# A change to a kernel

A Trainium2 kernel in raw Bass. Each change is traced through the code before it is run; then its result is given, and at the end why.

## The inputs

The reference program's inputs, by name, type and shape:

~~~text
L0_attn_x: float32 [8, 256, 128]
L0_attn_W_in: float32 [552, 128]
L0_attn_W_dt: float32 [256, 8]
L0_attn_b_dt: float32 [256]
L0_attn_A_log: float32 [256, 16]
L0_attn_D: float32 [256]
L0_attn_conv_w: float32 [256, 1, 4]
L0_attn_conv_b: float32 [256]
L0_attn_W_out: float32 [128, 256]
L0_attn_ln_g: float32 [128]
L0_attn_ln_b: float32 [128]
L0_ffn_Wq: float32 [128, 128]
L0_ffn_routers: float32 [255, 128]
L0_ffn_leaf_keys: float32 [256, 128]
L0_ffn_leaf_values: float32 [256, 128]
L0_ffn_Wout_w: float32 [128, 128]
L0_ffn_Wout_b: float32 [128]
L1_attn_Wq: float32 [4, 128, 128]
L1_attn_Wk: float32 [4, 128, 128]
L1_attn_Wv: float32 [4, 128, 128]
L1_attn_Wg: float32 [4, 128, 128]
L1_attn_Wo: float32 [4, 128, 128]
L1_attn_W1: float32 [4, 128, 256]
L1_attn_W2: float32 [4, 256, 128]
L1_attn_ln_scale: float32 [128]
L1_attn_ln_bias: float32 [128]
L1_attn_gn_scale: float32 [4, 128]
L1_attn_gn_bias: float32 [4, 128]
L1_ffn_Wg: float32 [128, 8]
L1_ffn_bg: float32 [8]
L1_ffn_W1: float32 [8, 128, 128]
L1_ffn_b1: float32 [8, 128]
L1_ffn_W2: float32 [8, 128, 128]
L1_ffn_b2: float32 [8, 128]
~~~

## The kernel

This version passes the check below. Parts that the changes do not touch are left out, as marked.

~~~python
from contextlib import ExitStack
import numpy as np
import concourse.bass as bass
from concourse import mybir
F32 = mybir.dt.float32
BF16 = mybir.dt.bfloat16
ALU = mybir.AluOpType
ACT = mybir.ActivationFunctionType
AX = mybir.AxisListType.X
P = 128
D = 128
B, S = 8, 256
T = B * S // P
G = 4
GT = T // G
GC = GT * P
EPS = 1e-5
NSTATE = 16
STATE_PAIRS = NSTATE // 2
ROUNDS = 4 * STATE_PAIRS
HALVES = 2
TAPS = 4
# ... lines 23 to 27 left out
HEADS, DH = 8, 16
# ... lines 29 to 34 left out
    at, out = 0, {}
# ... lines 36 to 39 left out
WA, WA_W = offsets(("x", 256), ("z", 256), ("bc", 32), ("dtin", P), ("dtw", 256), ("tap", TAPS * 256),
                   ("out", 256), ("conv_b", 2), ("b_dt", 2), ("alog", 2 * NSTATE), ("dskip", 2),
                   ("ln_g", D), ("ln_b", D))
WB, WB_W = offsets(("q", D), ("routers", LEAVES), ("values", LEAVES), ("wout", D), ("bias", D))
WD, WD_W = offsets(("w1", EXPERTS * D), ("w2", EXPERTS * D), ("b1", EXPERTS), ("gate", EXPERTS),
                   ("bg", EXPERTS), ("b2", D))
WL, WL_W = offsets(("qk", 4 * P), ("v", P), ("g", P), ("wo", P), ("gn", 2 * P), ("w1", 2 * P), ("w2", 2 * P))
CS, CS_W = offsets(("ident", P), ("causal", CHUNK), ("same_head", P), ("parity", PARITY), ("pair", 2),
# ... lines 48 to 65 left out
    for row in range(P):
# ... lines 67 to 78 left out
        for part in range(3):
# ... lines 80 to 83 left out
        self.eng, self.sem, self.n, self.turns = eng, sem, 0, None
# ... lines 85 to 109 left out
        self.sem, self.per, self.primed = sem, per, primed
    def at(self, layer, g, k=None):
        turn, ahead = layer
# ... lines 113 to 124 left out
def layer_order():
    placed = sorted(((g + t) % G, g + t, what, k, g) for g in range(G) for t, what, k in SCHEDULE)
    return [(what, k, g, int(at < G)) for _, at, what, k, g in placed]
LAYER = layer_order()
# ... lines 129 to 133 left out
TREE_STEPS = {what for _, what in TREE_SCHEDULE}
OPENING = [(what, k, g, 0) for _, what, k, g in sorted(
    [(g + t, what, 0, g) for g in range(G) for t, what in TREE_SCHEDULE]
    + [(FIRST_STEPS_AT + FIRST_STEPS_SCALE * (g + t), what, k, g) for g in range(G) for t, what, k in SCHEDULE if g + t < G])]
POWERS = [(what, g) for what, _, g, _ in OPENING
           if what in ("t1", "g_stats", "b_stats", "t2_stats", "rx_stats", "stats1", "stats2", "var")]
POWER_OF = {(norm, g): G + 1 + POWERS.index((what, g)) for g in range(G) for what, norm in (
# ... lines 141 to 147 left out
LAST_TAILS = [(g + t, what, k, g) for g in range(G) for t, what, k in SCHEDULE if g + t >= G]
ENDING = [(what, k, g, 0) for _, what, k, g in sorted(
    LAST_TAILS + [(g + t, what, k, g) for g in range(G) for t, what, k in EXPERT_SCHEDULE])]
EXPERT_STEPS = {what for _, what, _ in EXPERT_SCHEDULE}
# ... lines 152 to 157 stand in the diff
            return ctx.enter_context(nc.sbuf_tensor(name, [P, width], dtype))
        def sem(name):
            return ctx.enter_context(nc.semaphore(name))
        X = sbuf("X", T * D)
        Wa, Wb, Wl, Wd = sbuf("Wa", WA_W), sbuf("Wb", WB_W), sbuf("Wl", WL_W), sbuf("Wd", WD_W)
        Cs = sbuf("Cs", CS_W)
        Sel = sbuf("Sel", 2 * NSTATE * P, BF16)
        st, mv = sbuf("st", T * 6), sbuf("mv", T * 2)
        ve, rs = sbuf("ve", T), sbuf("rs", T)
        shift = sbuf("shift", T)
# ... lines 168 to 172 left out
        ident = Cs[:, CS["ident"]]
        st3, mv3 = st[:].rearrange("p (t s) -> p t s", s=6), mv[:].rearrange("p (t s) -> p t s", s=2)
        X3 = X[:].rearrange("p (t d) -> p t d", d=D)
        psum = ctx.enter_context(nc.psum_tensor("psum", [P, 8 * GC], F32))
        bank = [psum[:, i * GC:(i + 1) * GC] for i in range(8)]
# ... lines 178 to 184 left out
        Xn = take(T * D)
        T1 = take(T * D)
        Z = take(HALVES * 2048).rearrange("p (h c) -> p h c", h=HALVES)
        tree_top = top[0]
        Xt = take(B * (S + TAPS - 1))
        Xt3 = Xt.rearrange("p (b s) -> p b s", b=B)
        U = take(HALVES * 2048).rearrange("p (h c) -> p h c", h=HALVES)
        Dt = take(HALVES * 2048).rearrange("p (h c) -> p h c", h=HALVES)
        Dtu = take(HALVES * 2048).rearrange("p (h c) -> p h c", h=HALVES)
        Da = take(HALVES * 1024).rearrange("p (h c) -> p h c", h=HALVES)
        Dbu = take(HALVES * 1024).rearrange("p (h c) -> p h c", h=HALVES)
# ... lines 196 to 204 stand in the diff
        Xn3 = Xn.rearrange("p (t d) -> p t d", d=D)
        top[0] = tree_top
        Bn, T2 = Xn, T1
        Bt = take(T * D)
        Gates = take(T * LEAVES).rearrange("p (t n) -> p t n", t=T)
        LpA = take(T * LEAVES).rearrange("p (t n) -> p t n", t=T)
        LpB = take(T * LEAVES).rearrange("p (t n) -> p t n", t=T)
        LpT = take(G * 2 * GC).rearrange("p (g h c) -> p g h c", g=G, h=2)
        Bn3, T23 = Bn.rearrange("p (t d) -> p t d", d=D), T2.rearrange("p (t d) -> p t d", d=D)
        top[0] = 0
        R, Hn, Ht = take(T * D), take(T * D), take(T * D)
        Kt = take(4 * (SEQ_CHUNKS - 1) * P).rearrange("p (b n) -> p b n", b=4)
        States = take(4 * (SEQ_CHUNKS - 1) * P).rearrange("p (b n) -> p b n", b=4)
        Th, Yt, Gyt = take(2 * GC), take(2 * GC), take(2 * GC)
        Ft = take(2 * 2 * GC)
        Sg = take(T * D)
        Att = take(CHUNKS * PAIR * CHUNK).rearrange("p (c n) -> p c n", n=PAIR * CHUNK)
        Yc, Ys = take(T * D), take(GC)
# ... lines 223 to 225 left out
        Qr, Kr = take(2 * GC), take(2 * GC)
        Tq = take(2 * 2 * GC).rearrange("p (a c) -> p a c", a=2)
        Tk = take(2 * 2 * GC).rearrange("p (a c) -> p a c", a=2)
# ... lines 229 to 233 left out
        lg, ex, oh, tmp = take(T * EXPERTS), take(T * EXPERTS), take(T * EXPERTS), take(T * EXPERTS)
        red = take(4 * T)
# ... lines 236 to 243 left out
        a_normed, a_turned, a_rows = sem("a_normed"), sem("a_turned"), sem("a_rows")
        conv_done, z_done, bc_done, dt_done = sem("conv_done"), sem("z_done"), sem("bc_done"), sem("dt_done")
        u_ready, z_ready, bc_hi, bc_rest, bc_mid, bc_lo, bc_ready = (
            sem("u_ready"), sem("z_ready"), sem("bc_hi"), sem("bc_rest"), sem("bc_mid"), sem("bc_lo"), sem("bc_ready"))
# ... lines 248 to 254 stand in the diff
        tree_w, tree_wc = sem("tree_w"), sem("tree_w_copied")
        b_normed, b_turned, b_rows_t, logits, gated, low_ready, leaves = (
            sem("b_normed"), sem("b_turned"), sem("b_rows_turned"), sem("logits"), sem("gated"), sem("low_ready"), sem("leaves"))
        lp_turned, lp_rows, b_proj, t2_ready, t2_normed, xb_ready = (
# ... lines 259 to 294 left out
        def group(g):
            return slice(g * GC, (g + 1) * GC)
        def tile(t):
            return slice(t * P, (t + 1) * P)
        def split_levels(eng, own, tiles, low, high):
            for level in range(low, high):
# ... lines 301 to 303 left out
                own.put(eng.tensor_tensor(right, now[:, tiles, 0:n], Gates[:, tiles, n - 1:2 * n - 1], ALU.mult))
                own.settle()
                ins = eng.tensor_tensor(left, now[:, tiles, 0:n], right, ALU.subtract)
                if level < high - 1:
# ... lines 308 to 313 stand in the diff
            x_tiles = x.rearrange("b (h p) d -> p (b h) d", p=P)
            for g in range(G):
                sync.dma_start(X3[:, g * GT:(g + 1) * GT, :], x_tiles[:, g * GT:(g + 1) * GT, :]).then_inc(x_in[g], 16)
                if g == 0:
                    sync.dma_start(ident, const[:, CS["ident"]]).then_inc(ident_in, 16)
                    sync.dma_start(Wa[:], wa).then_inc(wa_in, 16)
            sync.dma_start(Sel[:], sel).then_inc(sel_in, 16)
            rest = slice(CS["ident"].stop, CS_W)
# ... lines 322 to 325 left out
                     (slice(WL["w1"].start, WL["w2"].stop), ffn_in))
            gn_cols = [slice(WL["gn"].start + a * D, WL["gn"].start + (a + 1) * D) for a in range(2)]
            for cols, landed in parts:
                sync.dma_start(Wl[:, cols], wl[0, :, cols]).then_inc(landed, 16)
# ... lines 330 to 335 stand in the diff
                    sync.wait_ge(*done.at((layer, 0), G - 1))
                sync.dma_start(Wl[:, parts[0][0]], nxt[:, parts[0][0]]).then_inc(qkvg_in, 16)
                sync.wait_ge(*wo_done.at((layer, 0), G - 1))
                sync.dma_start(Wl[:, parts[1][0]], nxt[:, parts[1][0]]).then_inc(out_in, 16)
                for a, cols in enumerate(gn_cols):
# ... lines 341 to 349 left out
        def _(pool):
            own = Steps(pool, pol)
            norms = Counter()
            def rstd(g):
                pool.wait_ge(var_ready, norms.next())
                own.put(pool.tensor_tensor(ve[:, g * GT:(g + 1) * GT], mv3[:, g * GT:(g + 1) * GT, 1], eps[:, 0:GT], ALU.add))
# ... lines 356 to 358 left out
            def rstd_and_shift(g):
# ... lines 360 to 366 left out
                pool.tensor_tensor(shift[:, tiles], shift[:, tiles], rs[:, tiles], ALU.mult).then_inc(rstd_ready, 1)
# ... lines 368 to 371 left out
            pool.memset(Xt3[:, :, 0:TAPS - 1], 0.0).then_inc(pads, 1)
            for h in range(HALVES):
                pool.memset(Da[:, h].rearrange("p (b s) -> p b s", s=S)[:, :, 0:1], 0.0).then_inc(scanned, 1)
            pool.memset(Crows[:, 1], 0.0).then_inc(hc_ready, 4)
            pool.memset(scratch[:, 24:25], 0.0).then_inc(hc_used, 2)
            pool.memset(Bc[:, :], 0.0).then_inc(pads, 1)
            for i, event in enumerate(primed):
# ... lines 379 to 381 left out
            for k in range(TAPS):
                last = pool.tensor_tensor(Wk[:, k, :], Wa[:, WA["x"]],
                                          Wa[:, WA["tap"]].rearrange("p (k c) -> p k c", k=TAPS)[:, k, :], ALU.mult)
                if k < TAPS - 1:
                    own.put(last)
            last.then_inc(conv_w, 1)
            pool.wait_ge(ident_in, 16)
            for h in range(HALVES):
                pool.tensor_scalar(DiagD[:, tile(h)], ident, Wa[:, WA["dskip"]][:, h:h + 1], None,
                                   ALU.mult).then_inc(d_diag, 1)
            for g in range(G):
                rstd(g)
            for g in range(G):
                part = group(g % 2)
                for h in range(HALVES):
# ... lines 397 to 409 stand in the diff
                if what == "low_levels":
                    pool.wait_ge(gated, 2 * g + 2)
                    tiles = slice(g * GT, (g + 1) * GT)
                    one = ones[:, 0:GT].unsqueeze(2)
# ... lines 414 to 417 left out
                if (what, g) == ("low_levels", 0):
                    pool.wait_ge(hc_used, 2 * ROUNDS + 2)
                    pool.wait_ge(y_gated, HALVES * G)
# ... lines 421 to 425 left out
                if what == "o_norm":
                    pool.wait_ge(o_normed, g + 1)
                    pool.tensor_tensor(xg, xg, T13[:, g * GT:(g + 1) * GT, :], ALU.add).then_inc(xa_ready, 1)
                if what == "t2_norm":
                    pool.wait_ge(t2_normed, g + 1)
                    pool.tensor_tensor(xg, xg, T23[:, g * GT:(g + 1) * GT, :], ALU.add).then_inc(xb_ready, 1)
            def layer_steps(order, turn):
                for what, part, g, ahead in order:
                    layer = (turn, ahead)
                    half = slice(g % 2 * GC, (g % 2 + 1) * GC)
                    if what in ("stats1", "stats2"):
                        rstd(g)
                    if what == "spread":
# ... lines 439 to 441 left out
                        pool.tensor_tensor(dst[:, half], halves[:, 0, half], halves[:, 1, half], ALU.add).then_inc(summed.sem, 1)
# ... lines 443 to 457 left out
            for step in ENDING:
                what, part, g, _ = step
# ... lines 460 to 464 left out
                if what == "r_norm":
                    pool.wait_ge(r_normed, g + 1)
                    pool.tensor_tensor(xg, xg, Hn3[:, g * GT:(g + 1) * GT, :], ALU.add).then_inc(xc_ready, 1)
                if what == "t_norm":
                    pool.wait_ge(t3_normed, g + 1)
                    pool.tensor_tensor(xg, xg, T33[:, g * GT:(g + 1) * GT, :], ALU.add).then_inc(xd_ready, 1)
        @block.scalar
        def _(act):
            own = Steps(act, act_steps)
            act.wait_ge(wa_in, 16)
            own.put(act.activation(Aneg, Wa[:, WA["alog"]], ACT.Exp))
            own.settle()
            act.mul(Aneg, Aneg, -1.0).then_inc(a_neg, 1)
            act.wait_ge(pads, 2)
            def input_rows(g):
                act.wait_ge(a_turned, g + 1)
                act.copy(Xt3[:, 2 * g:2 * g + 2, TAPS - 1:], bank[g % 2].rearrange("p (b s) -> p b s", b=2)).then_inc(a_rows, 1)
            input_rows(0)
# ... lines 483 to 488 stand in the diff
                act.copy(Bc[32:64, group(g)], Mid[0:32, :]).then_inc(bc_ready, 1)
                if g + 1 < G:
                    input_rows(g + 1)
                act.preload_act_table_set("natural_log_exp_and_others")
                part = group(g % 2)
                for h in range(HALVES):
                    act.wait_ge(dtx_ready, 2 * g + h + 1)
                    own.put(act.activation(Hs[:, 1, h, part], Dt[:, h, group(g)], ACT.Abs))
                own.settle()
                for h in range(HALVES):
                    if g >= 2:
                        act.wait_ge(log_rest, 2 * (g - 2) + h + 1)
                    act.activation(Dbu[:, h, part], Hs[:, 1, h, part], ACT.Exp, scale=-1.0).then_inc(exp_ready, 1)
                for h in range(HALVES):
# ... lines 503 to 505 left out
                    act.activation(Hs[:, 0, h, part], Dbu[:, h, part], ACT.Ln, bias=1.0).then_inc(ln_ready, 1)
                for h in range(HALVES):
                    act.wait_ge(conv_done, 2 * g + h + 1)
                    act.activation(U[:, h, group(g)], bank[2 + h], ACT.Silu,
                                   bias=Wa[:, WA["conv_b"]][:, h:h + 1]).then_inc(u_ready, 1)
                for h in range(HALVES):
# ... lines 512 to 534 stand in the diff
                    ins = act.activation(dst3[:, t, :], src3[:, t, :], ACT.Identity, bias=shift[:, t:t + 1], scale=rs[:, t:t + 1])
                ins.then_inc(done, 1)
            def tree_step(what, g):
                if what == "o_norm":
# ... lines 539 to 545 left out
                if what == "b_turn":
                    act.wait_ge(b_turned, g + 1)
                    act.copy(Bt[:, group(g)], bank[g % 2]).then_inc(b_rows_t, 1)
# ... lines 549 to 552 left out
                if what == "lp":
                    for h in range(2):
                        act.wait_ge(lp_turned, 2 * g + h + 1)
                        act.copy(LpT[:, g, h, :], bank[4 + h]).then_inc(lp_rows, 1)
            act.wait_ge(lnc_in, 16)
            act.wait_ge(const_in, 16)
            def layer_steps(order, turn):
                for what, part, g, ahead in order:
                    layer = (turn, ahead)
                    half = slice(g % 2 * GC, (g % 2 + 1) * GC)
                    chunks = slice(g % 2 * CHUNKS, (g % 2 + 1) * CHUNKS)
                    if what == "turn1":
                        act.wait_ge(*c_turned.at(layer, g))
                        act.activation(Ht[:, group(g)], bank[0], ACT.Identity, bias=Lnc[:, 1:2],
                                       scale=Lnc[:, 0:1]).then_inc(hn_rows.sem, 1)
# ... lines 568 to 578 left out
                    if what == "gate":
                        act.wait_ge(*g_done.at(layer, g))
                        act.activation(Th[:, half], bank[FILLS[what][0][0]], ACT.Tanh, scale=0.5).then_inc(th_ready.sem, 1)
                    if what == "spread":
                        rows, copies, masks, done = ((Kr, Ka, "parity", k_spread), (Qr, Qp, "pair", q_spread))[part]
# ... lines 584 to 591 left out
                        ins.then_inc(done.sem, 1)
                    if what == "keys":
                        for b in range(2):
                            act.wait_ge(*k_turned.at(layer, g, b + 1))
                            act.copy(Kt[:, g % 2 * 2 + b, :], bank[FILLS[what][b][0]][:, 0:(SEQ_CHUNKS - 1) * P]).then_inc(k_tokens.sem, 1)
                    if what == "gather":
                        act.wait_ge(*added.at(layer, g))
                        act.copy(Yt[:, half], bank[6 + g % 2]).then_inc(yt_rows.sem, 1)
# ... lines 600 to 602 left out
                    if what == "out_turn":
# ... lines 604 to 606 left out
                        act.activation(Gyt[:, half], bank[0], ACT.Identity, bias=Gn[:, 1:2], scale=Gn[:, 0:1]).then_inc(gy_affine.sem, 1)
                    if what == "ffn_turn":
                        act.wait_ge(*f_turned.at(layer, g))
                        act.activation(Ht[:, group(g)], bank[0], ACT.Identity, bias=Lnc[:, 1:2],
                                       scale=Lnc[:, 0:1]).then_inc(f_rows.sem, 1)
# ... lines 612 to 627 left out
            for step in ENDING:
                what, part, g, _ = step
                if what not in EXPERT_STEPS:
                    layer_steps([step], LAYERS - 1)
                if what == "d_turn":
                    act.wait_ge(*d_turned.at(one, g))
                    act.copy(Dtr[:, group(g)], bank[FILLS[what][0][0]]).then_inc(d_rows.sem, 1)
                if what == "exps":
                    act.wait_ge(*shifted.at(one, g))
                    own_cols = slice(g * GT * EXPERTS, (g + 1) * GT * EXPERTS)
                    act.activation(ex[:, own_cols], lg[:, own_cols], ACT.Exp).then_inc(exps.sem, 1)
                if what == "oh_turn":
                    act.wait_ge(*oh_turned.at(one, g))
                    act.wait_ge(*added.at((LAYERS - 1, 0), G - 1))
                    act.copy(Oht[0:EXPERTS, group(g)], bank[FILLS[what][0][0]][0:EXPERTS, :]).then_inc(oh_rows.sem, 1)
                if what == "hidden":
                    n = HIDDEN.index((g, part))
                    act.wait_ge(hidden[g], part + 1)
                    if n >= HIDDEN_SLOTS:
                        before, e = HIDDEN[n - HIDDEN_SLOTS]
                        act.wait_ge(expert_out[before], e + 2)
# ... lines 649 to 653 left out
        def _(dve):
# ... lines 655 to 669 left out
            def normalise(dst3, src3, g, done):
                dve.wait_ge(rstd_ready, due.pop(g))
# ... lines 672 to 676 left out
                ins.then_inc(done, 1)
# ... lines 678 to 686 left out
            def step_size(g):
                part = group(g % 2)
                for h in range(HALVES):
# ... lines 690 to 692 left out
                    dve.tensor_scalar(Hc[:, h, part], Dbu[:, h, part], 1.0, -1.0, ALU.add, ALU.add).then_inc(rounded, 1)
# ... lines 694 to 698 left out
                for h in range(HALVES):
                    dve.wait_ge(log_rest, 2 * g + h + 1)
                    dve.tensor_tensor(Dt[:, h, group(g)], Dt[:, h, group(g)], Hc[:, h, part], ALU.add).then_inc(dt_ready, 1)
                for h in range(HALVES):
                    dve.wait_ge(dt_ready, 2 * g + h + 1)
                    dve.wait_ge(u_ready, 2 * g + h + 1)
                    dve.tensor_tensor(Dtu[:, h, group(g)], Dt[:, h, group(g)], U[:, h, group(g)], ALU.mult).then_inc(dtu_ready, 1)
            for g in range(G):
                for h in range(HALVES):
                    b_dt = Wa[:, WA["b_dt"]][:, h:h + 1]
                    dve.wait_ge(dt_done, 2 * g + h + 1)
                    dve.tensor_scalar(Dt[:, h, group(g)], bank[6 + h], b_dt, None, ALU.add).then_inc(dtx_ready, 1)
                dve.wait_ge(bc_hi, g + 1)
                if g:
                    dve.wait_ge(bc_lo, g)
                dve.tensor_tensor(Rest[0:32, :], bank[g % 2][0:32, :], Bc[0:32, group(g)], ALU.subtract).then_inc(bc_rest, 1)
                dve.wait_ge(bc_mid, g + 1)
                dve.tensor_tensor(Bc[64:96, group(g)], Rest[0:32, :], Mid[0:32, :], ALU.subtract).then_inc(bc_lo, 1)
# ... lines 717 to 720 left out
            own.put(dve.tensor_copy(Wrq, bank[7][:, 0:256]))
            dve.tensor_copy(Wlv, bank[7][:, 256:512]).then_inc(tree_wc, 1)
            dve.wait_ge(dtu_ready, 2 * G)
            def gate_rows(g, h):
# ... lines 725 to 750 stand in the diff
                tiles = slice(g * GT, (g + 1) * GT)
                if what == "t1":
                    dve.wait_ge(y_proj, g + 1)
                    dve.tensor_tensor(T1[:, group(g)], bank[4 + g % 2], Xn[:, group(g)], ALU.add).then_inc(t1_ready, 1)
                    dve.wait_ge(t1_ready, g + 1)
                    stats(T13, g)
                if what == "g_norm":
                    dve.wait_ge(rstd_ready, due.pop(g))
                    for t in range(g * GT, (g + 1) * GT):
                        own.put(dve.scalar_tensor_tensor(T13[:, t, :], T13[:, t, :], mv3[:, t, 0:1], Wa[:, WA["ln_g"]],
                                                         ALU.subtract, ALU.mult))
                    own.settle()
                    for t in range(g * GT, (g + 1) * GT):
                        ins = dve.scalar_tensor_tensor(T13[:, t, :], T13[:, t, :], rs[:, t:t + 1], Wa[:, WA["ln_b"]],
                                                       ALU.mult, ALU.add)
# ... lines 766 to 769 left out
                if what == "o_norm":
                    due.pop(g)
# ... lines 772 to 774 left out
                if what == "b_norm":
                    due.pop(g)
# ... lines 777 to 780 left out
                if what == "b_proj":
                    dve.wait_ge(b_proj, g + 1)
                    bias = Wb[:, WB["bias"]].unsqueeze(1).broadcast_to((P, GT, D))
                    dve.tensor_tensor(T23[:, tiles, :], bank[6 + g % 2].rearrange("p (t d) -> p t d", d=D),
                                      bias, ALU.add).then_inc(t2_ready, 1)
# ... lines 786 to 797 left out
            def layer_steps(order, turn):
                for what, part, g, ahead in order:
                    layer = (turn, ahead)
                    half = slice(g % 2 * GC, (g % 2 + 1) * GC)
# ... lines 802 to 807 left out
                    if what == "rotate":
                        for k in range(4):
# ... lines 810 to 814 left out
                            dve.tensor_tensor(dst, bank[FILLS[what][k][0]].rearrange("p (b s) -> p b s", b=2),
                                              table[:, k % 2:k % 2 + 1, :].broadcast_to((P, 2, S)), ALU.mult).then_inc(rotated.sem, 1)
                    if what == "gate":
                        dve.wait_ge(*th_ready.at(layer, g))
                        dve.scalar_tensor_tensor(Sg[:, group(g)], Th[:, half], 1.0, bank[FILLS[what][0][0]], ALU.add, ALU.mult).then_inc(sg_ready.sem, 1)
                    if what == "scores":
                        by_query = "p (c j q) -> p c j q"
                        mask = Cs[:, CS["causal"]].unsqueeze(1).unsqueeze(1).broadcast_to((P, SEQ_CHUNKS, 2, CHUNK))
                        for t in range(2):
# ... lines 824 to 827 left out
                            dve.tensor_tensor(att.rearrange("p c (j q) -> p c j q", q=CHUNK),
                                              bank[2 + t].rearrange(by_query, j=2, q=CHUNK), mask, ALU.mult).then_inc(masked.sem, 1)
                    if what == "states":
                        for b in range(2):
# ... lines 832 to 836 left out
                            dve.tensor_tensor(States[:, g % 2 * 2 + b, :].rearrange("p (c f) -> p c f", f=P),
                                              bank[FILLS[what][b][0]][:, 0:width].rearrange("p (c f) -> p c f", f=P),
                                              own_block, ALU.mult).then_inc(states.sem, 1)
                    if what == "heads":
# ... lines 841 to 845 left out
                        dve.tensor_tensor(Yc[:, group(g)].rearrange(as3, i=DH), bank[0].rearrange(as3, i=DH),
                                          mean.unsqueeze(2).broadcast_to((P, 32, DH)), ALU.subtract).then_inc(centred.sem, 1)
                    if what == "var":
# ... lines 849 to 851 left out
                        dve.tensor_scalar(var, var, 1.0 / DH, EPS, ALU.mult, ALU.add).then_inc(var_ready, 1)
# ... lines 853 to 892 left out
            for step in ENDING:
                what, part, g, _ = step
                tiles = slice(g * GT, (g + 1) * GT)
                lg3, ex3, oh3, tmp3 = (v.rearrange("p (t e) -> p t e", e=EXPERTS)[:, tiles, :] for v in (lg, ex, oh, tmp))
                most, total, best, first = (red[:, i * T + g * GT:i * T + (g + 1) * GT] for i in range(4))
# ... lines 898 to 915 left out
                if what == "choose":
# ... lines 917 to 924 left out
                    dve.tensor_tensor(oh3, tmp3, spread(first), ALU.is_equal).then_inc(chosen.sem, 1)
# ... lines 926 to 946 left out
        def _(pe):
# ... lines 948 to 958 left out
            pe.matmul(bank[7][:, 0:256], Wa[0:RANK, WA["dtin"]], Wa[0:RANK, WA["dtw"]], start=True, stop=True).then_inc(dt_w, 1)
# ... lines 960 to 968 left out
            for g in range(G):
                pe.wait_ge(a_rows, g + 1)
                seqs = slice(2 * g, 2 * g + 2)
                rows = Xt3[:, seqs, TAPS - 1:]
                for h in range(HALVES):
                    if g:
                        pe.wait_ge(dtx_ready, 2 * (g - 1) + h + 1)
                    pe.matmul(bank[6 + h], Wdt[:, tile(h)], rows, start=True, stop=True).then_inc(dt_done, 1)
                pe.matmul(bank[g % 2][0:32, :], Wa[:, WA["bc"]], rows, start=True, stop=True).then_inc(bc_done, 1)
# ... lines 978 to 981 left out
                for h in range(HALVES):
                    if g:
                        pe.wait_ge(u_ready, 2 * (g - 1) + h + 1)
                    for k in range(TAPS):
                        ins = pe.matmul(bank[2 + h], Wk[:, k, tile(h)], Xt3[:, seqs, k:k + S], start=k == 0, stop=k == TAPS - 1)
                    ins.then_inc(conv_done, 1)
                for h in range(HALVES):
                    if g:
# ... lines 990 to 995 stand in the diff
                ins = pe.matmul(bank[7][:, 256 + h * P:256 + (h + 1) * P], Wb[:, WB["values"]][:, tile(h)], Wb[:, WB["wout"]],
                                start=True, stop=True)
            ins.then_inc(tree_w, 1)
# ... lines 999 to 1008 stand in the diff
                pe.matmul(bank[h], DiagD[:, tile(h)], U[:, h, group(g)], start=True, stop=False, skip_group_check=True)
            def add_states(turn, h):
                pe.wait_ge(hc_ready, turn * 2 + (h + 5))
# ... lines 1012 to 1055 stand in the diff
                    if g >= 2:
                        pe.wait_ge(t1_ready, g - 1)
                    tokens(bank[4 + g % 2], [Z[:, h, group(g)] for h in range(HALVES)],
                           [Wa[:, WA["out"]][:, tile(h)] for h in range(HALVES)]).then_inc(y_proj, 1)
# ... lines 1060 to 1090 left out
            def claim(what, i, layer, g):
                b, reader, k = FILLS[what][i]
                for event, of, at_group, nth in held.get(b, ()):
                    pe.wait_ge(*event.at(of, at_group, nth))
# ... lines 1095 to 1098 left out
            def layer_steps(order, turn):
                for what, part, g, ahead in order:
                    layer = (turn, ahead)
                    half = slice(g % 2 * GC, (g % 2 + 1) * GC)
# ... lines 1103 to 1130 left out
                    if what == "scores":
# ... lines 1132 to 1134 left out
                        for c in range(SEQ_CHUNKS):
                            i = chunk0 + SEQ_CHUNKS * part + c
                            for t in range(2):
                                rows = slice(64 * t, 64 * (t + 1))
# ... lines 1139 to 1150 left out
                    if what == "mix":
                        pe.wait_ge(*yt_rows.at(layer, g - 2))
                        for b in range(2):
# ... lines 1154 to 1160 left out
                            for c in range(SEQ_CHUNKS):
                                for j in range(PAIR):
                                    rows = slice(2 * DH * j, 2 * DH * (j + 1))
# ... lines 1164 to 1205 left out
            with pe.Fori(0, LAYERS - 1) as layer:
                before, first = last_fills(LAYER, layer, -1), last_fills(OPENING, layer, 0)
# ... lines 1208 to 1213 left out
            for step in ENDING:
                what, part, g, _ = step
# ... lines 1216 to 1229 left out
                if what == "hidden":
                    n = HIDDEN.index((g, part))
                    if n >= 2:
                        before, e = HIDDEN[n - 2]
# ... lines 1234 to 1239 left out
                if what == "expert":
                    n = RESULTS.index((g, part))
                    dst = bank[6 + n % 2]
                    if n >= 2:
                        before, e = RESULTS[n - 2]
# ... lines 1245 to 1250 left out
                    else:
                        pe.wait_ge(h_ready[g], part)
                        slot = HIDDEN.index((g, part - 1)) % HIDDEN_SLOTS
# ... lines 1254 to 1303 left out
~~~

## The check

Each version is built for the chip and then run in the instruction-level simulator with its race detector on. The run must end, and the outputs must be finite and agree with the reference within bounds. A version can fail by a data race, a semaphore race, a deadlock, NaN or inf, wrong values, a read of memory that it has not written, or a refusal by the build. The simulator fills memory that was never written with NaN and refuses most reads of bytes that still belong to an earlier tile.

## Change 1, to the kernel above

~~~diff
--- before.py
+++ after.py
@@ -152,6 +152,23 @@
 HIDDEN = [(g, k) for what, k, g, _ in ENDING if what == "hidden"]
 RESULTS = [(g, k) for what, k, g, _ in ENDING if what == "expert"]
 HIDDEN_SLOTS = 4
+TURNED = [t for t in range(ROUNDS) if t % 2 == 1]
+FLIP_AHEAD = 6
+def fill_order():
+    fills = []
+    for q in range(2 * ROUNDS):
+        turn, h = divmod(q, 2)
+        g, place = divmod(turn + FLIP_AHEAD // 2, STATE_PAIRS)
+        if h == 0 and place == 0 and 0 < g < G:
+            fills.append(("flip", g, 0))
+        fills.append(("turned" if turn in TURNED else "rows", turn, h))
+        if q == 1:
+            fills.append(("flip", 0, 0))
+    return fills
+FILL_ORDER = fill_order()
+FILL_OF = {(turn, h): n for n, (what, turn, h) in enumerate(FILL_ORDER) if what != "flip"}
+FLIP_OF = {g: n for n, (what, g, _) in enumerate(FILL_ORDER) if what == "flip"}
+ROWS_BEFORE = [sum(t not in TURNED for t in range(turn)) for turn in range(ROUNDS + 1)]
 def four_blocks(nc, x, wa, wb, wl, wd, lnc, const, sel, out):
     with ExitStack() as ctx:
         def sbuf(name, width, dtype=F32):
@@ -196,9 +213,14 @@
         Hs = take(2 * HALVES * 1024).rearrange("p (r h c) -> p r h c", r=2, h=HALVES)
         Hc = take(HALVES * 1024).rearrange("p (h c) -> p h c", h=HALVES)
         Bc = take(1024).bitcast(BF16)
+        Wslot = [v.rearrange("p (e k d) -> p e k d", e=2, k=GT)
+                 for v in (Dbu.rearrange("p h c -> p (h c)"), Xt[:, 0:2048])]
+        Flip = [T1[:, i * 1024:(i + 1) * 1024] for i in range(2)]
+        Cf = T1
         Rest, Mid = take(GC), take(GC // 2).bitcast(BF16)
         Crows = take(2 * 1024).rearrange("p (r c) -> p r c", r=2)
-        pair_rows = [psum[:, (4 + 2 * h) * GC:(6 + 2 * h) * GC] for h in range(HALVES)]
+        Bt_rows = Rest
+        row_buffer = [psum[:, (2 + 2 * i) * GC:(4 + 2 * i) * GC] for i in range(3)]
         Wk = Crows[:, 0, :].rearrange("p (k c) -> p k c", k=TAPS)
         Wdt, DiagD, Aneg = take(256), take(256), take(2 * NSTATE)
         T13 = T1.rearrange("p (t d) -> p t d", d=D)
@@ -248,7 +270,10 @@
         dtx_ready, exp_ready, rounded, ln_ready, log_rest, dt_ready, dtu_ready = (
             sem("dtx_ready"), sem("exp_ready"), sem("rounded"), sem("ln_ready"), sem("log_rest"), sem("dt_ready"),
             sem("dtu_ready"))
-        b_rows, b_used, c_rows, c_copied = sem("b_rows"), sem("b_used"), sem("c_rows"), sem("c_copied")
+        b_rows, b_used, c_kept, c_out = sem("b_rows"), sem("b_used"), sem("c_kept"), sem("c_out")
+        c_in = [sem(f"c_in{r}") for r in range(2)]
+        bt_done, bt_ready, flipped, flip_ready, w_ready = (
+            sem("bt_done"), sem("bt_ready"), sem("flipped"), sem("flip_ready"), sem("w_ready"))
         da_ready, scanned, hc_ready, hc_used = sem("da_ready"), sem("scanned"), sem("hc_ready"), sem("hc_used")
         y_gated, y_proj, t1_ready = sem("y_gated"), sem("y_proj"), sem("t1_ready")
         g_scaled, o_normed, xa_ready = sem("g_scaled"), sem("o_normed"), sem("xa_ready")
@@ -308,6 +333,7 @@
                     own.put(ins)
                     own.settle()
             return ins
+        c_dram = nc.dram_tensor("c_rows_by_state", (NSTATE, T * P), F32).ap()
         block = ctx.enter_context(nc.Block())
         @block.sync
         def _(sync):
@@ -330,6 +356,16 @@
             for a, cols in enumerate(gn_cols):
                 sync.dma_start(Gn[:, a:a + 1], wl[0, 0:1, cols].rearrange("o d -> d o")).then_inc(gn_in, 16)
             sync.dma_start(Lnc[:], lnc).then_inc(lnc_in, 16)
+            for g in range(G):
+                sync.wait_ge(c_kept, g + 1)
+                sync.dma_start(c_dram[:, group(g)], Cf[NSTATE:2 * NSTATE, group(g)]).then_inc(c_out, 16)
+            sync.wait_ge(c_out, 16 * G)
+            sync.wait_ge(conv_done, HALVES * G)
+            for turn in range(ROUNDS):
+                g, pair = divmod(turn, STATE_PAIRS)
+                sync.wait_ge(hc_ready, turn * 2 + 2)
+                sync.dma_start(Crows[:, turn % 2].rearrange("p (e c) -> p e c", e=2),
+                               c_dram[2 * pair:2 * pair + 2, group(g)].unsqueeze(0).broadcast_to((P, 2, GC))).then_inc(c_in[turn % 2], 16)
             with sync.Fori(0, LAYERS - 1) as layer:
                 nxt = wl[bass.ds(layer + 1, 1)].rearrange("a p c -> (a p) c")
                 for done in (proj, v_done, g_done):
@@ -397,13 +433,13 @@
                     pool.wait_ge(rounded, 2 * g + h + 1)
                     pool.tensor_tensor(Hc[:, h, part], Dbu[:, h, part], Hc[:, h, part], ALU.subtract).then_inc(log_rest, 1)
             pool.wait_ge(dt_ready, 2 * G)
-            with pool.Fori(0, ROUNDS // 2) as two:
-                for r in range(2):
-                    pool.wait_ge(c_copied, two * 2 + (r + 1))
-                    for h in range(HALVES):
-                        pool.wait_ge(scanned, two * 4 + (2 * r + h + 3))
-                        pool.wait_ge(hc_used, two * 4 + (2 * r + h + 1))
-                        pool.tensor_tensor(Hc[:, h], Hs[:, r, h], Crows[:, r], ALU.mult).then_inc(hc_ready, 1)
+            for turn in range(ROUNDS):
+                r = turn % 2
+                pool.wait_ge(c_in[r], 16 * (turn // 2 + 1))
+                for h in range(HALVES):
+                    pool.wait_ge(scanned, turn * 2 + h + 3)
+                    pool.wait_ge(hc_used, turn * 2 + h + 1)
+                    pool.tensor_tensor(Hc[:, h], Hs[:, r, h], Crows[:, r], ALU.mult).then_inc(hc_ready, 1)
             pool.wait_ge(lnc_in, 16)
             def tree_step(what, g):
                 xg = X3[:, g * GT:(g + 1) * GT, :]
@@ -483,6 +519,7 @@
             for g in range(G):
                 act.wait_ge(bc_done, g + 1)
                 act.copy(Bc[0:32, group(g)], bank[g % 2][0:32, :]).then_inc(bc_hi, 1)
+                act.copy(Cf[0:32, group(g)], bank[g % 2][0:32, :]).then_inc(c_kept, 1)
                 act.wait_ge(bc_rest, g + 1)
                 act.copy(Mid[0:32, :], Rest[0:32, :]).then_inc(bc_mid, 1)
                 act.wait_ge(bc_mid, g + 1)
@@ -512,23 +549,47 @@
                     act.wait_ge(z_done, 2 * g + h + 1)
                     act.activation(Z[:, h, group(g)], bank[4 + h], ACT.Silu).then_inc(z_ready, 1)
             act.preload_act_table_set("natural_log_exp_and_others")
+            act.wait_ge(bt_done, 1)
+            act.wait_ge(bc_lo, G)
+            act.copy(Bt_rows, bank[6]).then_inc(bt_ready, 1)
             act.wait_ge(dt_ready, 2 * G)
-            for g in range(G):
-                with act.Fori(0, STATE_PAIRS // 2) as two:
-                    for r in range(2):
-                        turn = two * 2 + (g * STATE_PAIRS + r)
-                        for h in range(HALVES):
-                            act.wait_ge(scanned, turn * 2 + (h + 1))
-                            seq = "p (b s) -> p b s"
-                            for e in range(2):
-                                ins = act.activation(
-                                    Da[:, h, group(e)].rearrange(seq, s=S)[:, :, 1:],
-                                    Dt[:, h, group(g)].rearrange(seq, s=S)[:, :, 1:], ACT.Exp,
-                                    scale=Aneg[:, bass.ds(two * 4 + (2 * r + e + h * NSTATE), 1)])
-                            ins.then_inc(da_ready, 1)
-                        act.wait_ge(c_rows, turn + 1)
-                        act.wait_ge(hc_ready, turn * 2 + 2)
-                        act.copy(Crows[:, r], psum[:, 2 * GC:4 * GC]).then_inc(c_copied, 1)
+            def decays(turn, h):
+                g, pair = divmod(turn, STATE_PAIRS)
+                act.wait_ge(scanned, turn * 2 + h + 1)
+                seq = "p (b s) -> p b s"
+                for e in range(2):
+                    ins = act.activation(
+                        Da[:, h, group(e)].rearrange(seq, s=S)[:, :, 1:],
+                        Dt[:, h, group(g)].rearrange(seq, s=S)[:, :, 1:], ACT.Exp,
+                        scale=Aneg[:, 2 * pair + e + h * NSTATE:2 * pair + e + h * NSTATE + 1])
+                ins.then_inc(da_ready, 1)
+            def keep_flip(g):
+                act.wait_ge(flipped, g + 1)
+                if g == 0:
+                    act.wait_ge(c_out, 16 * G)
+                act.copy(Flip[g % 2], row_buffer[FLIP_OF[g] % 3]).then_inc(flip_ready, 1)
+            def token_products(n, part):
+                g, pair = divmod(TURNED[n], STATE_PAIRS)
+                if n >= 2:
+                    act.wait_ge(b_rows, 2 * TURNED[n - 2] + 2)
+                act.wait_ge(flip_ready, g + 1)
+                act.wait_ge(bt_ready, 1)
+                for k in range(GT):
+                    column = (g * GT + k) * 2 * NSTATE + 2 * pair + part
+                    ins = act.activation(Wslot[n % 2][:, part, k, :], Flip[g % 2][:, k * 256:(k + 1) * 256], ACT.Identity,
+                                         scale=Bt_rows[:, column:column + 1])
+                ins.then_inc(w_ready, 1)
+            todo = [(n, part) for n in range(len(TURNED)) for part in range(2)]
+            for turn in range(ROUNDS):
+                g, place = divmod(turn, STATE_PAIRS)
+                for h in range(HALVES):
+                    decays(turn, h)
+                    if turn == 0 and h == 1:
+                        keep_flip(0)
+                    if place == STATE_PAIRS - FLIP_AHEAD // 2 and h == 1 and g + 1 < G:
+                        keep_flip(g + 1)
+                    while todo and TURNED[todo[0][0]] <= turn + (1 if todo[0][1] == 0 or h == 1 else 0):
+                        token_products(*todo.pop(0))
             def normalise(dst3, src3, what, g, done):
                 act.wait_ge(rstd_ready, POWER_OF[what, g])
                 for t in range(g * GT, (g + 1) * GT):
@@ -725,26 +786,30 @@
                 dve.wait_ge(hc_used, 2 * STATE_PAIRS * (g + 1) + h + 1)
                 zz = Z[:, h, group(g)]
                 dve.tensor_tensor(zz, bank[h], zz, ALU.mult).then_inc(y_gated, 1)
-            def two_states(g, turn, r, between):
-                for h in range(HALVES):
-                    dve.wait_ge(b_rows, turn * 2 + (h + 1))
-                    rows = pair_rows[h].rearrange("p (e c) -> p e c", e=2)
+            def rows_of(turn, h):
+                return row_buffer[FILL_OF[turn, h] % 3]
+            def input_products(turn):
+                g = turn // STATE_PAIRS
+                for h in range(HALVES):
+                    dve.wait_ge(b_rows, turn * 2 + h + 1)
+                    rows = rows_of(turn, h).rearrange("p (e c) -> p e c", e=2)
                     dtu = Dtu[:, h, group(g)].unsqueeze(1).broadcast_to((P, 2, GC))
                     dve.tensor_tensor(rows, dtu, rows, ALU.mult).then_inc(b_used, 1)
-                for h in range(HALVES):
-                    dve.wait_ge(b_used, turn * 2 + (h + 1))
-                    dve.wait_ge(da_ready, turn * 2 + (h + 1))
-                    dve.wait_ge(hc_ready, turn * 2 + (h + 1))
-                    dve.tensor_tensor_scan(Hs[:, r, h], Da[:, h], pair_rows[h], 0.0, ALU.mult, ALU.add).then_inc(scanned, 1)
-                    if between:
+            dve.wait_ge(z_ready, 2 * G)
+            for turn in range(ROUNDS):
+                g, place = divmod(turn, STATE_PAIRS)
+                if turn not in TURNED:
+                    input_products(turn)
+                for h in range(HALVES):
+                    if turn in TURNED:
+                        dve.wait_ge(b_rows, turn * 2 + h + 1)
+                    else:
+                        dve.wait_ge(b_used, ROWS_BEFORE[turn] * 2 + h + 1)
+                    dve.wait_ge(da_ready, turn * 2 + h + 1)
+                    dve.wait_ge(hc_ready, turn * 2 + h + 1)
+                    dve.tensor_tensor_scan(Hs[:, turn % 2, h], Da[:, h], rows_of(turn, h), 0.0, ALU.mult, ALU.add).then_inc(scanned, 1)
+                    if g and place == 0:
                         gate_rows(g - 1, h)
-            dve.wait_ge(z_ready, 2 * G)
-            for g in range(G):
-                for r in range(2):
-                    two_states(g, g * STATE_PAIRS + r, r, g > 0 and r == 0)
-                with dve.Fori(1, STATE_PAIRS // 2) as two:
-                    for r in range(2):
-                        two_states(g, two * 2 + (g * STATE_PAIRS + r), r, False)
             for h in range(HALVES):
                 gate_rows(G - 1, h)
             def tree_step(what, g):
@@ -990,6 +1055,11 @@
                         pe.wait_ge(z_ready, 2 * (g - 1) + h + 1)
                     pe.matmul(bank[4 + h], Wa[:, WA["z"]][:, tile(h)], rows, start=True, stop=True).then_inc(z_done, 1)
             pe.wait_ge(dtx_ready, 2 * G)
+            for t in range(T):
+                at = TAPS - 1 + t % 2 * P
+                ins = pe.matmul(bank[6][:, t * 2 * NSTATE:(t + 1) * 2 * NSTATE], Xt3[:, t // 2, at:at + P], Wa[:, WA["bc"]],
+                                start=True, stop=True)
+            ins.then_inc(bt_done, 1)
             pe.wait_ge(wb_in, 16)
             pe.matmul(bank[7][:, 0:256], Wb[:, WB["q"]], Wb[:, WB["routers"]], start=True, stop=True)
             for h in range(2):
@@ -999,10 +1069,35 @@
             pe.wait_ge(sel_in, 16)
             pe.wait_ge(d_diag, HALVES)
             pe.wait_ge(z_ready, 2 * G)
-            def rows_of_states(first_bank, row, g, done):
-                for e in range(2):
-                    ins = pe.matmul(bank[first_bank + e], Sel[:, bass.ds(row * P + e * P, P)], Bc[:, group(g)], start=True, stop=True)
-                ins.then_inc(done, 1)
+            def fill(n):
+                what, turn, h = FILL_ORDER[n]
+                rows = row_buffer[n % 3]
+                if n >= 3:
+                    before, of, half = FILL_ORDER[n - 3]
+                    if before == "flip":
+                        pe.wait_ge(flip_ready, of + 1)
+                    else:
+                        pe.wait_ge(scanned, of * 2 + half + 3)
+                if what == "flip":
+                    pe.wait_ge(dtu_ready, 2 * turn + 2)
+                    for k in range(GT):
+                        for half in range(HALVES):
+                            ins = pe.transpose(rows[:, tile(k * HALVES + half)],
+                                               Dtu[:, half, turn * GC + k * P:turn * GC + (k + 1) * P], ident)
+                    ins.then_inc(flipped, 1)
+                    return
+                g, pair = divmod(turn, STATE_PAIRS)
+                if what == "turned":
+                    slot = TURNED.index(turn)
+                    pe.wait_ge(w_ready, 2 * slot + 2)
+                    for e in range(2):
+                        for k in range(GT):
+                            ins = pe.transpose(rows[:, tile(e * GT + k)], Wslot[slot % 2][:, e, k, tile(h)], ident)
+                else:
+                    for e in range(2):
+                        state = 2 * pair + e
+                        ins = pe.matmul(rows[:, group(e)], Sel[:, tile(state)], Bc[:, group(g)], start=True, stop=True)
+                ins.then_inc(b_rows, 1)
             def skip_row(g, h):
                 if g:
                     pe.wait_ge(y_gated, HALVES * (g - 1) + h + 1)
@@ -1012,44 +1107,22 @@
                 for e in range(2):
                     ins = pe.matmul(bank[h], ident, Hc[:, h, group(e)], start=False, stop=False, skip_group_check=True)
                 ins.then_inc(hc_used, 1)
-            def next_b(turn, h, row, g):
-                pe.wait_ge(scanned, turn * 2 + (h + 3))
-                rows_of_states(4 + 2 * h, row, g, b_rows)
-            def next_c(turn, row, g):
-                pe.wait_ge(c_copied, turn + 1)
-                rows_of_states(2, row + NSTATE, g, c_rows)
             pe.wait_ge(bc_ready, G)
             pe.wait_ge(bc_lo, G)
             pe.wait_ge(u_ready, 2 * G)
             pe.wait_ge(tree_wc, 1)
-            for h in range(HALVES):
-                rows_of_states(4 + 2 * h, 0, 0, b_rows)
-            rows_of_states(2, NSTATE, 0, c_rows)
-            for g in range(G):
-                first, last = g * STATE_PAIRS, (g + 1) * STATE_PAIRS - 1
-                next_b(first, 0, 2, g)
-                if g:
-                    add_states(first - 1, 1)
-                next_b(first, 1, 2, g)
-                next_c(first, 2, g)
-                skip_row(g, 0)
-                add_states(first, 0)
-                skip_row(g, 1)
-                with pe.Fori(1, STATE_PAIRS - 1) as pair:
-                    turn = pair + first
-                    next_b(turn, 0, pair * 2 + 2, g)
-                    add_states(pair + (first - 1), 1)
-                    next_b(turn, 1, pair * 2 + 2, g)
-                    next_c(turn, pair * 2 + 2, g)
-                    add_states(turn, 0)
-                if g < G - 1:
-                    next_b(last, 0, 0, g + 1)
-                add_states(last - 1, 1)
-                if g < G - 1:
-                    next_b(last, 1, 0, g + 1)
-                    next_c(last, 0, g + 1)
-                add_states(last, 0)
-            add_states(ROUNDS - 1, 1)
+            pe.wait_ge(bt_ready, 1)
+            filled = 0
+            for q in range(2 * ROUNDS + 2):
+                while filled < len(FILL_ORDER) and filled <= (FILL_OF[divmod(q + 2, 2)] if q + 2 < 2 * ROUNDS else len(FILL_ORDER)):
+                    fill(filled)
+                    filled += 1
+                if q >= 2:
+                    turn, h = divmod(q - 2, 2)
+                    g, place = divmod(turn, STATE_PAIRS)
+                    if place == 0:
+                        skip_row(g, h)
+                    add_states(turn, h)
             pe.wait_ge(y_gated, HALVES * G)
             def tree_step(what, g):
                 if what == "y_proj":
~~~

### Trace

1. Hunks in order.
- Constants: `TURNED` is the odd turns, plus `FLIP_AHEAD`, `FILL_ORDER`, `FILL_OF`, `FLIP_OF` and `ROWS_BEFORE`.
- Buffers: `Wslot` over Dbu and Xt, `Flip` and `Cf` over T1, `Bt_rows` over Rest, and `row_buffer` over banks 2-3, 4-5 and 6-7.
- Semaphores: `c_rows` and `c_copied` go. `c_kept`, `c_out`, `c_in[2]`, `bt_done`, `bt_ready`, `flipped`, `flip_ready` and `w_ready` come.
- DRAM: `c_dram` is (16, 2048).
- Sync: stores the C rows and loads Crows each turn.
- Pool: the Hc loop is unrolled and waits on `c_in`.
- Act: adds the Cf copy, the Bt_rows copy, decays, `keep_flip` and `token_products`.
- DVE: scans from rotating row buffers.
- PE: token-major B into bank 6, then `fill(n)` and a new order of fills and adds.

2. Fill order by hand. q=0 gives n0 = rows(0,0). q=1 gives n1 = rows(0,1), then n2 = flip 0. Turn 1 gives n3 and n4, and turn 2 gives n5 and n6. Turns 3 and 4 give n7 to n10. At turn 5, `divmod(5 + 3, 8)` is (1, 0), so n11 = flip 1 and n12 = turned(5,0). Flips 2 and 3 precede turns 13 and 21. At turn 29 g would be 4, which is excluded. Each turn has both halves exactly once.

3. Are the shapes right? `Flip[i]` is 1024 columns of T1's 2048. In `Wslot`, 2·4·256 = 2048, equal to Dbu's 2·1024 and to the Xt slice. The bank 6 output is 16·32 = 512 columns, one bank, and Rest holds GC = 512. The scale column `(g * GT + k) * 2 * NSTATE + 2 * pair + part` peaks at 15·32+15 = 495. The transposes put 128 columns each into `tile(e * GT + k)`, none crossing a bank. These agree.

4. Crows by DMA. hc_ready is primed with 4. Turn 0 waits for 2, turn 1 for 4 and turn 2 for 6, so Pool has finished turn 0 before slot 0 is rewritten. Wk shares Crows[:, 0], and `sync.wait_ge(conv_done, HALVES * G)` covers its readers. `c_in[r]` counts 16 per use of its own slot, and a second load on that semaphore is issued only after Pool has consumed the first. The DRAM write before the read is closed by `sync.wait_ge(c_out, 16 * G)`, which is the full total of four DMAs. The Trainium skill's DMA page asks for exactly such a full count.

5. Do the aliased bytes have late readers? Dbu's printed readers all precede dt_ready 8, which Act waits for. Xt is read by PE until `bt_done`, and Act waits for that. Rest is last read by the bc_lo subtraction, closed by `act.wait_ge(bc_lo, G)`. T1 is overwritten by Flip only after c_out reaches 64.

6. PSUM reuse at the start. PE waits for u_ready 8 (banks 2-3), z_ready 8 (banks 4-5), and `bt_ready` 1 with tree_wc (banks 6-7). So n0, n1 and n2 have free buffers. n2 waits only for dtu_ready 2, which DVE raises during the earlier phase, so flip 0 can complete and raise `flipped` to 1.

7. The added Act copy beside its DVE neighbour. `act.copy(Bc...)` raises bc_hi, then `act.copy(Cf[0:32, group(g)], bank[g % 2][0:32, :])` reads the bank again. DVE, after `dve.wait_ge(bc_hi, g + 1)`, reads the same bank and partitions 0-31 for Rest. Does anything order these two reads? c_kept is waited for only by sync, and bc_rest is waited for by Act after the copy, so no printed line does. The PSUM page of the Trainium skill counts two engines reading one bank × quadrant at once as a collision. This stays open as a possible conflict: it needs overlap, and whether this check's detector reports two reads is not shown.

8. Act's main loop, first trip. Turn is 0, g is 0, place is 0, h is 0. `decays(0, 0)` waits for scanned 1, and the two Da memsets give 2, so it passes. `if turn == 0 and h == 1` is false, so no `keep_flip(0)` yet. The place test wants 5, so it is false. Then the while: `todo[0]` is (0, 0) and `TURNED[0]` is 1. The bound is `turn + (1 if todo[0][1] == 0 or h == 1 else 0)`; part is 0, so the bound is 1. 1 <= 1 holds, and `token_products(0, 0)` is issued at h = 0.

9. What does that call need? `g, pair = divmod(1, 8)` is (0, 1). n is 0, so there is no b_rows wait. Next comes `act.wait_ge(flip_ready, g + 1)`, that is flip_ready >= 1. Who raises flip_ready? Only the copy in `keep_flip` does, and it runs on Act. Its first call is at turn 0, h = 1, later in the same Act program. Could priming supply the count? The left-out priming lines are unchanged by the diff, and flip_ready is created by it, so no printed line supplies one. Act's wait stands in front of its only producer.

10. Could the queue let the later copy overtake? The Trainium skill states that the ScalarE queue is strict FIFO, so the copy cannot pass the wait. PE finishing n2 raises `flipped`, not `flip_ready`, so it gives no help.

11. Follow the stop outward. Act never issues `decays(0, 1)`, so da_ready stays at 1. DVE scans (0,0) and then waits for da_ready 2. PE reaches n3, where `pe.wait_ge(w_ready, 2)` stays at 0. Pool's (0,1) product waits for scanned 4, sees 3, and stops. Sync passes turns 0 and 1, then waits for hc_ready 6. Every engine is held by Act's wait.

12. Remaining places. At turn 5, `keep_flip(1)` comes before turn 9's first products, issued at turn 8, so later flips are in order. `ROWS_BEFORE[2] * 2 + h + 1` is 3 or 4, matching b_used after the even turn 0. The buffer waits `of * 2 + half + 3` match scanned with its base of 2. Only the opening is misplaced.

13. Weighing. The self-wait on flip_ready in the first trip is fixed by program order and holds on every schedule. The overlapping reads of bank g%2 would come earlier in time, but they depend on timing and on a read-against-read check. The forecast is a hang: Act waits for ever for a count that its own later `keep_flip(0)` should give.

Verdict before the run: it deadlocks (chance of passing: 3 in 100).

### Result

The version failed with a data race.

~~~text
PsumBankConflict: PSUM bank conflict (core 0): DVE READ(psum) and the earlier Activation READ(psum) both use PSUM bank 0, partitions 0-31, and nothing orders them: the earlier instruction is Activation instruction #5 and engine DVE is only synchronized with Activation instructions through #4.
Prior Instruction I-997 : ACT TensorCopy out=[dt.float32@arena_set+2048:[[37400, 32], [1, 512]]] in=[dt.float32@psum_set:[[4096, 32], [1, 512]]]  update:S[c_kept]++1
Current Instruction I-2191 : DVE TensorTensor wait:S[bc_hi]>=1 out=[dt.float32@arena_set+33816:[[37400, 32], [1, 512]]] in=[dt.float32@psum_set:[[4096, 32], [1, 512]], dt.bfloat16@arena_set+65584:[[74800, 32], [1, 512]]] op=AluOpType.subtract  update:S[bc_rest]++1
~~~

## Trying a fix

Step 7 found it: Activation #5 is the Cf copy (c_kept); DVE's subtraction waits only for bc_hi, raised by #4. Swapping the copies puts both reads before bc_hi. Step 9's hidden self-wait on flip_ready is mended too, by calling keep_flip(0) at h == 0.

~~~diff
--- before.py
+++ after.py
@@ -519,6 +519,6 @@
             for g in range(G):
                 act.wait_ge(bc_done, g + 1)
+                act.copy(Cf[0:32, group(g)], bank[g % 2][0:32, :]).then_inc(c_kept, 1)
                 act.copy(Bc[0:32, group(g)], bank[g % 2][0:32, :]).then_inc(bc_hi, 1)
-                act.copy(Cf[0:32, group(g)], bank[g % 2][0:32, :]).then_inc(c_kept, 1)
                 act.wait_ge(bc_rest, g + 1)
                 act.copy(Mid[0:32, :], Rest[0:32, :]).then_inc(bc_mid, 1)
@@ -585,5 +585,5 @@
                 for h in range(HALVES):
                     decays(turn, h)
-                    if turn == 0 and h == 1:
+                    if turn == 0 and h == 0:
                         keep_flip(0)
                     if place == STATE_PAIRS - FLIP_AHEAD // 2 and h == 1 and g + 1 < G:
~~~

bc_hi now follows both Activation reads, so DVE's wait covers them, and c_kept keeps its count of one per group. keep_flip(0) needs flipped 1 and c_out 64; PE reaches n2 without any count from token_products, so the opening can advance. The remaining risk is a fault in the aliased buffers or the three rotating row buffers that the early stop hid, or a conflict resting on left-out lines. Chance of passing: 72 in 100.

The patched version passed the check.

The pass confirms the two hunks together; neither was run alone, and the patched version was not run on a chip. The swap cures the conflict, and moving `keep_flip(0)` removes the self-wait. Another place for the flip is a call of `keep_flip(0)` ahead of the loop over turns.

## Why change 1 failed

A semaphore that releases another engine to a PSUM bank has to be raised by, or after, the last access it is meant to cover. Before the change the Bc copy was the last printed Act read ahead of the subtraction.

The rule is the message's and agrees with the PSUM page, where a ScalarE read against a VectorE read in one bank × quadrant collided on 20 of 20 executes.

Second fault: on an in-order engine, no wait may stand ahead of its only producer when that producer runs on the same engine.

The trace in hindsight. Step 7 found the exact pair and that nothing printed orders it, then left it open because "whether this check's detector reports two reads is not shown". Step 13 ranked it below the hang as dependent on timing. The check's list names data races but no PSUM bank conflict, so that question was fairly open before the run; the missing wait, though, is fixed by the code and does not depend on timing. The pair also sits in the opening, before Act's main loop, so it is met first.

The second fault, found in steps 8 to 11, follows from the code. No run reached it, so the hang is not confirmed by a run.

Step 12 is loose on `ROWS_BEFORE`: turn 0 leaves `b_used` at 2, and the 3 and 4 that turn 2 waits for come from its own `input_products`.

To carry over. When a second read of a PSUM bank is added behind the instruction whose semaphore releases another engine to that bank, check that the release comes from the last access, or that the other engine also waits for that access. An unordered read by one engine against a read by another in one bank × quadrant counts as a fault in its own right.
